# A change to a kernel

A Trainium2 kernel in Tile. Each change is traced through the code before it is run; then its result is given, and at the end why.

## The inputs

From the reference program:

~~~python
kernel_name = 'mk_seq_preln_d1_jaxref_r4_f75eec'
_drawn_inputs = setup_inputs
def setup_inputs(seed: int=0):
    np.random.seed(seed)
    _w = jnp.asarray
    def _L0_attn_setup():
        import jax, jax.numpy as jnp
        import numpy as np
        D_IN = 256
        D_OUT = 256
        key = jax.random.key(seed)
        kx, kq, kk, kv = jax.random.split(key, 4)
        x = jax.random.normal(kx, (4, 512, D_IN), dtype=jnp.float32)
        s = 1.0 / np.sqrt(D_IN)
        Wq = jax.random.uniform(kq, (D_IN, D_OUT), jnp.float32, -s, s)
        Wk = jax.random.uniform(kk, (D_IN, D_OUT), jnp.float32, -s, s)
        Wv = jax.random.uniform(kv, (D_IN, D_OUT), jnp.float32, -s, s)
        return {'x': x, 'Wq': Wq, 'Wk': Wk, 'Wv': Wv}
    _L0_attn_in = _L0_attn_setup()
    def _L0_ffn_setup():
        import jax, jax.numpy as jnp
        import numpy as np
        B, S, H = (2, 512, 256)
        E_ROUTED = 8
        TOP_K = 2
        I = 512
        key = jax.random.key(seed)
        ks = jax.random.split(key, 9)
        s = 0.02
        return {'x': jax.random.normal(ks[0], (B, S, H), dtype=jnp.float32), 'shared_gate': jax.random.normal(ks[1], (I, H), dtype=jnp.float32) * s, 'shared_up': jax.random.normal(ks[2], (I, H), dtype=jnp.float32) * s, 'shared_down': jax.random.normal(ks[3], (H, I), dtype=jnp.float32) * s, 'gate_w': jax.random.normal(ks[4], (E_ROUTED, H, I), dtype=jnp.float32) * s, 'up_w': jax.random.normal(ks[5], (E_ROUTED, H, I), dtype=jnp.float32) * s, 'down_w': jax.random.normal(ks[6], (E_ROUTED, I, H), dtype=jnp.float32) * s, 'router_w': jax.random.normal(ks[7], (E_ROUTED, H), dtype=jnp.float32) * s, 'routing_bias': jnp.zeros((E_ROUTED,), dtype=jnp.float32)}
    _L0_ffn_in = _L0_ffn_setup()
    _d = {'L0_attn_x': _L0_attn_in['x'], 'L0_attn_Wq': _L0_attn_in['Wq'], 'L0_attn_Wk': _L0_attn_in['Wk'], 'L0_attn_Wv': _L0_attn_in['Wv'], 'L0_ffn_shared_gate': _L0_ffn_in['shared_gate'], 'L0_ffn_shared_up': _L0_ffn_in['shared_up'], 'L0_ffn_shared_down': _L0_ffn_in['shared_down'], 'L0_ffn_gate_w': _L0_ffn_in['gate_w'], 'L0_ffn_up_w': _L0_ffn_in['up_w'], 'L0_ffn_down_w': _L0_ffn_in['down_w'], 'L0_ffn_router_w': _L0_ffn_in['router_w'], 'L0_ffn_routing_bias': _L0_ffn_in['routing_bias']}
    _x0 = _d['L0_attn_x']
    _d['L0_attn_x'] = jax.random.normal(jax.random.fold_in(jax.random.key(seed), 1), (8, 512, 256), dtype=_x0.dtype)
    del _x0
    return _d
def setup_inputs(seed=0):
    import zlib
    import numpy as np
    out = dict(_drawn_inputs(seed))
    spreads = {'L0_ffn_routing_bias': (0.0, 0.8)}
    factors = {'L0_ffn_gate_w': 3.398,
     'L0_ffn_up_w': 3.355,
     'L0_ffn_down_w': 3.355,
     'L0_ffn_router_w': 3.923,
     'L0_ffn_shared_gate': 2.858,
     'L0_ffn_shared_up': 2.692,
     'L0_ffn_shared_down': 2.703}
    for name, (base, spread) in spreads.items():
        noise = np.random.default_rng([zlib.crc32(name.encode()), seed]).standard_normal(out[name].shape)
        drawn = base * np.exp(spread * noise) if base else spread * noise
        out[name] = jnp.asarray(drawn.astype(out[name].dtype))
    for name, factor in factors.items():
        out[name] = (out[name] * factor).astype(out[name].dtype)
    return out
~~~

## The kernel

This version passes the check below.

~~~python
from contextlib import ExitStack
from functools import partial
import concourse.bass as bass
import concourse.tile as tile
from concourse import mybir
from concourse.bass import ds, ts
from concourse.masks import make_causal_mask, make_identity, make_upper_triangular
from concourse._compat import with_exitstack
F32 = mybir.dt.float32
I32 = mybir.dt.int32
AF = mybir.ActivationFunctionType
ALU = mybir.AluOpType
AX = mybir.AxisListType
PSUM = bass.MemoryType.PSUM
DRAM = bass.MemoryType.DRAM
P = 128
EPS = 1e-5
MASKED = -1e30
SYNC = mybir.DependencyInfo(mybir.DependencyClass.Sync, mybir.DependencyReason.DATA)
IN_TABLE = "the table's entries are worked out below from counts of tokens, and lie within these bounds for any counts"
@with_exitstack
def kernel_body(
    ctx: ExitStack,
    tc: tile.TileContext,
    x: bass.AP,
    wq: bass.AP,
    wk: bass.AP,
    wv: bass.AP,
    sh_gate: bass.AP,
    sh_up: bass.AP,
    sh_down: bass.AP,
    gate_w: bass.AP,
    up_w: bass.AP,
    down_w: bass.AP,
    router: bass.AP,
    r_bias: bass.AP,
    out: bass.AP,
):
    nc = tc.nc
    B, S, D = x.shape
    E, _, I = gate_w.shape
    TOP = 2
    NT = S // P
    ND = D // P
    NI = I // P
    NALL = B * NT
    T = B * S
    NS = (TOP * T + E * (P - 1)) // P
    OWN = T + P
    SPARE = NS - TOP * T // P
    PAIRS = (TOP * T // P - E) // 2
    REST = NS - 2 * PAIRS
    MEAN = TOP * T // P + E // 2 - PAIRS
    SURE = MEAN - 2
    END = PAIRS + REST
    ROWS = E * OWN + SPARE * P
    WD = NI * D
    WE = 2 * ND * I + WD
    W = D + 2
    Q = 32
    L = D * Q // P
    assert B == E, "each sequence's attention has one expert's down weights loaded beside it"
    EARLY = B // 2
    LATE = range(EARLY, B - 1)
    RS = 1.0 / D ** 0.5
    assert D == 256, "the scale of the scores is a power of two, so it goes into a weight exactly"
    const = ctx.enter_context(tc.tile_pool(name="const", bufs=1))
    keep = ctx.enter_context(tc.tile_pool(name="keep", bufs=1))
    small = ctx.enter_context(tc.tile_pool(name="small", bufs=4))
    dram = ctx.enter_context(tc.tile_pool(name="dram", bufs=1, space=DRAM))
    ps_t = ctx.enter_context(tc.tile_pool(name="ps_t", bufs=2, space=PSUM))
    ps_m = ctx.enter_context(tc.tile_pool(name="ps_m", bufs=4, space=PSUM))
    ps_o = ctx.enter_context(tc.tile_pool(name="ps_o", bufs=2, space=PSUM))
    rows_h = dram.tile([ROWS, W], F32, tag="rows_h", name="rows_h")
    rows_y = dram.tile([TOP * T + P, D], F32, tag="rows_y", name="rows_y")
    xn_d = {b: dram.tile([S, D], F32, tag=f"xnd{b}", name=f"xnd{b}") for b in range(2, B)}
    wv_sb = const.tile([P, ND, D], F32, tag="wv", name="wv_sb")
    w_qk = const.tile([P, ND, D], F32, tag="w_qk", name="w_qk")
    r_sb = const.tile([P, ND, P // NT], F32, tag="router", name="r_sb")
    nc.gpsimd.memset(r_sb, 0.0)
    bias_sb = const.tile([P, E], F32, tag="bias", name="bias_sb")
    ident = const.tile([P, P], F32, tag="ident", name="ident")
    make_identity(nc, ident)
    causal = const.tile([P, P], F32, tag="causal", name="causal")
    make_causal_mask(nc, causal, MASKED)
    minus_half = const.tile([P, NT], F32, tag="mhalf", name="minus_half")
    nc.gpsimd.memset(minus_half, -0.5)
    before = const.tile([P, P], F32, tag="before", name="before")
    make_upper_triangular(nc, before, 1.0, diag=False)
    ones = const.tile([P, P], F32, tag="ones", name="ones")
    nc.gpsimd.memset(ones, 1.0)
    order = const.tile([P, NT, E], F32, tag="order", name="order")
    base = const.tile([P, NT, E], F32, tag="base", name="base")
    for e in range(E):
        nc.gpsimd.memset(order[:, :, e : e + 1], float(E - e))
        nc.gpsimd.memset(base[:, :, e : e + 1], float(e * OWN))
    steps = const.tile([P, NALL], F32, tag="steps", name="steps")
    nc.gpsimd.iota(steps, pattern=[[P, NALL]], base=0, channel_multiplier=0,
                   allow_small_or_imprecise_dtypes=True)
    slot_no = const.tile([P, NS], F32, tag="slot_no", name="slot_no")
    nc.gpsimd.iota(slot_no, pattern=[[1, NS]], base=0, channel_multiplier=0,
                   allow_small_or_imprecise_dtypes=True)
    places = const.tile([P, NALL], F32, tag="places", name="places")
    nc.gpsimd.iota(places, pattern=[[TOP * P, NALL]], base=0, channel_multiplier=TOP,
                   allow_small_or_imprecise_dtypes=True)
    zeros = const.tile([P, W], F32, tag="zeros", name="zeros")
    nc.gpsimd.memset(zeros, 0.0)
    nc.gpsimd.memset(zeros[:, D : D + 1], -1.0)
    nc.gpsimd.iota(zeros[:, D + 1 : W], pattern=[[0, 1]], base=TOP * T, channel_multiplier=1,
                   allow_small_or_imprecise_dtypes=True)
    ready = []
    w_down = keep.tile([P, E * WD], F32, tag="w_down", name="w_down")
    w_sh = keep.tile([P, WE], F32, tag="w_sh", name="w_sh")
    total = [keep.tile([P, NT, D], F32, tag=f"total{b}", name=f"total{b}") for b in range(B)]
    shared = {b: keep.tile([P, NT, D], F32, tag=f"shared{b}", name=f"shared{b}") for b in range(B) if b not in LATE}
    hT_late = {b: keep.tile([P, ND, S], F32, tag=f"hTl{b}", name=f"hTl{b}") for b in LATE}
    def load_expert(dst, g, u, d):
        gu = ND * I
        nc.sync.dma_start(out=dst[:, :gu].rearrange("p (c i) -> p c i", c=ND), in_=g.rearrange("(c p) i -> p c i", p=P))
        nc.sync.dma_start(out=dst[:, gu : 2 * gu].rearrange("p (c i) -> p c i", c=ND), in_=u.rearrange("(c p) i -> p c i", p=P))
        return load_down(dst[:, 2 * gu :], d)
    def load_down(dst, d):
        return nc.sync.dma_start(out=dst.rearrange("p (c h) -> p c h", c=NI), in_=d.rearrange("(c p) h -> p c h", p=P))
    run = keep.tile([P, NT + 1, E], F32, tag="run", name="run")
    nc.gpsimd.memset(run, 0.0)
    hots = [keep.tile([P, NALL, E], F32, tag=f"hot{r}", name=f"hot{r}") for r in range(TOP)]
    tops = [keep.tile([P, NALL], F32, tag=f"top{r}", name=f"top{r}") for r in range(TOP)]
    def stats_of(mv, src, c):
        st = small.tile([P, 6], F32, tag="bnst", name="bnst")
        nc.vector.bn_stats(out=st, in_=src)
        nc.vector.bn_aggr(out=mv[:, c, :], in_=st)
    def rstd_of(rstd, mv):
        n = rstd.shape[1]
        var = small.tile([P, n], F32, tag=f"var{n}", name="var")
        nc.vector.tensor_scalar_add(var, mv[..., 1], EPS)
        return nc.gpsimd.tensor_tensor(out=rstd, in0=var, in1=minus_half[:, :n], op=ALU.pow).ins
    def lands(dma):
        dma = dma.ins
        tc.declare_no_dep(dma, group="dispatched", reason="every token and every blank has rows of its own")
        tc.add_to_no_dep_group("dispatched", dma)
        ready.append(dma)
    def plan_tiles(plan):
        pc = ps_o.tile([P, E], F32, tag="o", name="pc")
        nc.tensor.matmul(pc, lhsT=ones, rhs=run[:, NT, :], start=True, stop=True)
        count = plan.tile([P, E], F32, tag="count", name="count")
        nc.vector.tensor_copy(count, pc)
        blank = plan.tile([P, E], I32, tag="blank", name="blank")
        nc.vector.tensor_tensor(out=blank, in0=count, in1=base[:, 0, :], op=ALU.add)
        for e in range(E):
            row = nc.sync.value_load(blank[0:1, e : e + 1])
            row = nc.s_assert_within(row, e * OWN, e * OWN + T, skip_runtime_bounds_check_because=IN_TABLE)
            lands(nc.sync.dma_start(out=rows_h[ds(row, P), :], in_=zeros))
        more = plan.tile([P, E, NALL], F32, tag="more", name="more")
        nc.vector.tensor_tensor(
            out=more, in0=count.unsqueeze(2).to_broadcast([P, E, NALL]),
            in1=steps.unsqueeze(1).to_broadcast([P, E, NALL]), op=ALU.is_gt,
        )
        tiles = plan.tile([P, E], F32, tag="tiles", name="tiles")
        nc.vector.tensor_reduce(out=tiles, in_=more, axis=AX.X, op=ALU.add)
        pairs = plan.tile([P, E], F32, tag="pairs", name="pairs")
        nc.vector.tensor_reduce(out=pairs, in_=more[:, :, 1::2], axis=AX.X, op=ALU.add)
        pair_ends = plan.tile([P, E], F32, tag="pair_ends", name="pair_ends")
        nc.vector.tensor_tensor_scan(pair_ends, ones[:, :E], pairs, 0.0, ALU.mult, ALU.add)
        table = plan.tile([P, 3, PAIRS + REST], I32, tag="table", name="table")
        key = plan.tile([P, PAIRS + REST], F32, tag="key", name="key")
        def fill(at, n, rows, ends, weight, shift=0.0):
            past = plan.tile([P, n, E], F32, tag=f"past{n}", name="past")
            wide = [P, n, E]
            nc.vector.tensor_tensor(
                out=past, in0=ends.unsqueeze(1).to_broadcast(wide),
                in1=slot_no[:, :n].unsqueeze(2).to_broadcast(wide), op=ALU.is_le,
            )
            whose = plan.tile([P, n], F32, tag=f"whose{n}", name="whose")
            nc.vector.tensor_reduce(out=whose, in_=past, axis=AX.X, op=ALU.add)
            nc.vector.tensor_tensor(out=past, in0=past, in1=weight.unsqueeze(1).to_broadcast(wide), op=ALU.mult)
            first = plan.tile([P, n], F32, tag=f"first{n}", name="first")
            nc.vector.tensor_reduce(out=first, in_=past, axis=AX.X, op=ALU.add)
            nc.vector.scalar_tensor_tensor(
                out=first, in0=slot_no[:, :n], scalar=shift, in1=first, op0=ALU.add, op1=ALU.subtract
            )
            nc.vector.tensor_scalar(out=first, in0=first, scalar1=float(rows), scalar2=None, op0=ALU.mult)
            nc.vector.scalar_tensor_tensor(
                out=table[:, 0, ds(at, n)], in0=whose, scalar=float(OWN), in1=first, op0=ALU.mult, op1=ALU.add
            )
            for what, size in ((1, D), (2, WD)):
                nc.vector.tensor_scalar(
                    out=table[:, what, ds(at, n)], in0=whose, scalar1=float(E - 1), scalar2=float(size),
                    op0=ALU.min, op1=ALU.mult,
                )
            nc.vector.tensor_scalar(
                out=key[:, ds(at, n)], in0=whose, scalar1=-1.0, scalar2=float(E), op0=ALU.mult, op1=ALU.add
            )
        fill(0, PAIRS, 2 * P, pair_ends, pairs)
        upto = plan.tile([P, E + 1], F32, tag="upto", name="upto")
        nc.vector.memset(upto, 0.0)
        nc.vector.tensor_scalar(
            out=upto[:, 1:], in0=pair_ends, scalar1=float(PAIRS), scalar2=None, op0=ALU.min
        )
        taken = plan.tile([P, E + 1], F32, tag="taken", name="taken")
        nc.vector.memset(taken, 0.0)
        nc.vector.tensor_tensor(out=taken[:, :E], in0=upto[:, 1:], in1=upto[:, :E], op=ALU.subtract)
        nc.vector.tensor_scalar(out=taken, in0=taken, scalar1=2.0, scalar2=None, op0=ALU.mult)
        left = plan.tile([P, E], F32, tag="left", name="left")
        nc.vector.tensor_tensor(out=left, in0=tiles, in1=taken[:, :E], op=ALU.subtract)
        ends = plan.tile([P, E], F32, tag="ends", name="ends")
        nc.vector.tensor_tensor_scan(ends, ones[:, :E], left, 0.0, ALU.mult, ALU.add)
        used = plan.tile([P, 1], I32, tag="used", name="used")
        nc.vector.tensor_copy(used, ends[:, E - 1 : E])
        weight = plan.tile([P, E], F32, tag="weight", name="weight")
        nc.vector.tensor_tensor(out=weight, in0=tiles, in1=taken[:, 1:], op=ALU.subtract)
        fill(PAIRS, REST, P, ends, weight, taken[:, 0:1])
        both = plan.tile([P, NALL], F32, tag="both", name="both")
        nc.vector.tensor_tensor(out=both, in0=tops[0], in1=tops[1], op=ALU.add)
        nc.vector.reciprocal(both, both)
        for r in range(TOP):
            nc.vector.tensor_tensor(out=tops[r], in0=tops[r], in1=both, op=ALU.mult)
        return table, key, used
    with ExitStack() as first, ExitStack() as inner:
        beside = first.enter_context(tc.tile_pool(name="beside", bufs=2, side="right"))
        work = inner.enter_context(tc.tile_pool(name="work", bufs=2))
        def fold_qk():
            turned, loaded = [], []
            for n, w, queue in (("k", wk, nc.sync), ("q", wq, nc.scalar)):
                t = beside.tile([P, ND, D], F32, tag="hT", name=f"w{n}", bufs=3)
                asked = queue.dma_start(out=t, in_=w.rearrange("(p c) e -> p c e", c=ND))
                loaded.append(t)
            with tc.issue_after(asked.ins):
                nc.scalar.dma_start(out=wv_sb, in_=wv.rearrange("(p c) e -> p c e", c=ND))
            xb, _ = load_x(0)
            for n, t in zip("qk", loaded[::-1]):
                tT = work.tile([P, ND, D], F32, tag="qT", name=f"w{n}T")
                pt = ps_t.tile([P, ND, D], F32, tag="t", name="pt")
                for k in range(ND):
                    for c in range(ND):
                        begun = nc.tensor.transpose(pt[:, k, ts(c, P)], t[:, c, ts(k, P)], ident).ins
                nc.scalar.copy(tT, pt)
                turned.append(tT)
            wqT, wkT = turned
            for c in range(ND):
                pm = ps_m.tile([P, D], F32, tag="m", name="pm")
                for k in range(ND):
                    folded = nc.tensor.matmul(
                        pm, lhsT=wqT[:, k, ts(c, P)], rhs=wkT[:, k, :],
                        start=(k == 0), stop=(k == ND - 1),
                    )
                nc.scalar.activation(w_qk[:, c, :], pm, AF.Copy, scale=RS)
            return xb, begun, folded.ins
        def load_x(b):
            step = 1 if b == 0 else NT
            for c in range(0, NT, step):
                last = nc.sync.dma_start(
                    out=total[b][:, c : c + step, :],
                    in_=x[b, ds(c * P, step * P), :].rearrange("(c p) d -> p c d", p=P),
                )
            return total[b], last.ins
        def normalize(row, xb, c, mv, rstd):
            return nc.vector.tensor_scalar(
                out=row, in0=xb[:, c, :],
                scalar1=mv[:, c, 0:1], scalar2=rstd[:, c : c + 1],
                op0=ALU.subtract, op1=ALU.mult,
            )
        def turned(rows, dst):
            for k in range(ND):
                pt = ps_t.tile([P, S], F32, tag="t", name="pt")
                for c in range(NT):
                    nc.tensor.transpose(pt[:, ts(c, P)], rows[c][:, k, :], ident)
                nc.scalar.copy(dst[:, k, :], pt)
        def first_norm(xb, step=NT):
            mv = small.tile([P, NT, 2], F32, tag="mv", name="mv")
            rstd = small.tile([P, NT], F32, tag="rstd", name="rstd")
            for c in range(NT):
                stats_of(mv, xb[:, c, :], c)
                if c % step == step - 1:
                    rstd_of(rstd[:, c + 1 - step : c + 1], mv[:, c + 1 - step : c + 1, :])
            rows = work.tile([P, NT, D], F32, tag="xn", name="xn")
            for c in range(NT):
                normed = normalize(rows[:, c, :], xb, c, mv, rstd)
            return rows, normed.ins
        def turned_by_array(rows):
            xT = work.tile([P, ND, S], F32, tag="xT", name="xT")
            turned([rows[:, c, :].rearrange("p (l k) -> p k l", k=ND) for c in range(NT)], xT)
            return xT
        def sent_to_blocks(b, rows):
            nc.sync.dma_start(out=xn_d[b][:, :].rearrange("(c p) d -> p c d", p=P), in_=rows)
            blocks = work.tile([P, S // Q, L], F32, tag="blocks", name="blocks")
            for a in range(P // Q):
                nc.sync.dma_start(out=blocks[ts(a, Q)], in_=xn_d[b][:, ts(a, L)].rearrange("(s i) l -> i s l", i=Q))
            return blocks
        def turn_squares(xT, blocks, j):
            half = S // Q // 2
            nc.vector.transpose(
                out=xT[:, :, ts(j, S // 2)].rearrange("p k (s i) -> p k s i", i=Q),
                in_=blocks[:, ts(j, half), :].rearrange("p s (l k) -> p k s l", k=ND),
            )
        def project_q(xT, chunks=range(ND), qT=None):
            if qT is None:
                qT = work.tile([P, ND, S], F32, tag="qT", name="qT")
            for m in chunks:
                pm = ps_m.tile([P, S], F32, tag="m", name="pm")
                for k in range(ND):
                    nc.tensor.matmul(
                        pm, lhsT=w_qk[:, k, ts(m, P)], rhs=xT[:, k, :],
                        start=(k == 0), stop=(k == ND - 1),
                    )
                nc.scalar.copy(qT[:, m, :], pm)
            return qT
        def project_v(xT):
            v = work.tile([P, NT, D], F32, tag="v", name="v")
            for c in range(NT):
                pm = ps_m.tile([P, D], F32, tag="m", name="pm")
                for k in range(ND):
                    nc.tensor.matmul(
                        pm, lhsT=xT[:, k, ts(c, P)], rhs=wv_sb[:, k, :],
                        start=(k == 0), stop=(k == ND - 1),
                    )
                nc.vector.tensor_copy(v[:, c, :], pm)
            return v
        def scores(i, qT, xT):
            n = (i + 1) * P
            sc = ps_m.tile([P, S], F32, tag="m", name="sc")
            for k in range(ND):
                nc.tensor.matmul(
                    sc[:, :n], lhsT=qT[:, k, ts(i, P)], rhs=xT[:, k, :n],
                    start=(k == 0), stop=(k == ND - 1),
                )
            nc.vector.tensor_tensor(out=sc[:, ts(i, P)], in0=sc[:, ts(i, P)], in1=causal, op=ALU.add)
            top = small.tile([P, 1], F32, tag="top", name="top")
            nc.vector.tensor_reduce(out=top, in_=sc[:, :n], axis=AX.X, op=ALU.max, negate=True)
            ex = work.tile([P, S], F32, tag="ex", name="ex")
            tot = small.tile([P, 1], F32, tag="tot", name="tot")
            nc.scalar.activation(ex[:, :n], sc[:, :n], AF.Exp, bias=top, accum_out=tot)
            inv = small.tile([P, 1], F32, tag="inv", name="inv")
            nc.vector.reciprocal(inv, tot)
            return ex, inv
        marks = {}
        def attend(xb, i, ex, inv, v, mv, rstd, hn, meanwhile=None):
            n = (i + 1) * P
            pt = ps_t.tile([P, S], F32, tag="t", name="pt")
            for j in range(i + 1):
                nc.tensor.transpose(pt[:, ts(j, P)], ex[:, ts(j, P)], ident)
            exT = work.tile([P, S], F32, tag="exT", name="exT")
            marks["exT"] = nc.scalar.copy(exT[:, :n], pt[:, :n]).ins
            if meanwhile is not None:
                meanwhile()
            av = ps_o.tile([P, D], F32, tag="o", name="av")
            for j in range(i + 1):
                mixed = nc.tensor.matmul(
                    av, lhsT=exT[:, ts(j, P)], rhs=v[:, j, :], start=(j == 0), stop=(j == i)
                )
            summed = nc.vector.scalar_tensor_tensor(
                out=xb[:, i, :], in0=av, scalar=inv, in1=xb[:, i, :], op0=ALU.mult, op1=ALU.add
            )
            stats_of(mv, xb[:, i, :], i)
            power = rstd_of(rstd[:, i : i + 1], mv[:, i : i + 1, :])
            if i:
                with tc.issue_after(summed.ins):
                    normalize(hn[:, i - 1, :D], xb, i - 1, mv, rstd)
            return mixed.ins, summed.ins, power
        def route(b, hT, hn):
            lT = ps_o.tile([P, P], F32, tag="o", name="lT")
            for k in range(ND):
                for c in range(NT):
                    nc.tensor.matmul(
                        lT[ts(c, P // NT), :], lhsT=r_sb[:, k, :], rhs=hT[:, k, ts(c, P)],
                        start=(k == 0), stop=(k == ND - 1),
                    )
            logits = small.tile([P, P], F32, tag="logits", name="logits", bufs=2)
            nc.scalar.copy(logits, lT)
            pl = ps_o.tile([P, NT, P // NT], F32, tag="o", name="pl")
            nc.tensor.transpose(pl.rearrange("p c e -> p (c e)"), logits, ident)
            pl = pl[:, :, :E]
            wide = [P, NT, E]
            prob = small.tile(wide, F32, tag="prob", name="prob")
            nc.vector.tensor_tensor(out=prob, in0=pl, in1=bias_sb.unsqueeze(1).to_broadcast(wide), op=ALU.add)
            nc.scalar.activation(prob, prob, AF.Exp, scale=-1.0)
            nc.vector.tensor_scalar_add(prob, prob, 1.0)
            nc.vector.reciprocal(prob, prob)
            here = ts(b, NT)
            for r in range(TOP):
                top, hot = tops[r][:, here], hots[r][:, here, :]
                nc.vector.tensor_reduce(out=top, in_=prob, axis=AX.X, op=ALU.max)
                nc.vector.tensor_tensor(
                    out=hot, in0=prob, in1=top.unsqueeze(2).to_broadcast(wide), op=ALU.is_equal
                )
                nc.vector.tensor_tensor(out=hot, in0=hot, in1=order, op=ALU.mult)
                win = small.tile([P, NT], F32, tag="win", name="win")
                nc.vector.tensor_reduce(out=win, in_=hot, axis=AX.X, op=ALU.max)
                nc.vector.tensor_tensor(
                    out=hot, in0=order, in1=win.unsqueeze(2).to_broadcast(wide), op=ALU.is_equal
                )
                if r == 0:
                    nc.vector.tensor_copy(hn[:, :, D], win)
                    nc.vector.scalar_tensor_tensor(
                        out=prob, in0=hot, scalar=-2.0, in1=prob, op0=ALU.mult, op1=ALU.add
                    )
            mask = small.tile(wide, F32, tag="mask", name="mask")
            nc.vector.tensor_tensor(out=mask, in0=hots[0][:, here, :], in1=hots[1][:, here, :], op=ALU.add)
            if b:
                nc.vector.tensor_copy(run[:, 0, :], run[:, NT, :])
            for c in range(NT):
                marks["run"] = nc.vector.tensor_tensor(
                    out=run[:, c + 1, :], in0=run[:, c, :], in1=mask[:, c, :], op=ALU.add
                ).ins
            return mask
        def places_of(b, mask):
            here, wide = ts(b, NT), [P, NT, E]
            pp = ps_o.tile(wide, F32, tag="o", name="pp")
            nc.tensor.matmul(pp, lhsT=before, rhs=mask, start=True, stop=False)
            nc.tensor.matmul(pp, lhsT=ones, rhs=run[:, :NT, :], start=False, stop=True)
            place = small.tile(wide, F32, tag="place", name="place")
            nc.vector.tensor_tensor(out=place, in0=pp, in1=base, op=ALU.add)
            at = small.tile([P, TOP, NT], I32, tag="at", name="at")
            for r in range(TOP):
                pick = small.tile(wide, F32, tag="pick", name="pick")
                nc.vector.tensor_tensor(out=pick, in0=place, in1=hots[r][:, here, :], op=ALU.mult)
                slot = small.tile([P, NT], F32, tag="slot", name="slot")
                nc.vector.tensor_reduce(out=slot, in_=pick, axis=AX.X, op=ALU.add)
                nc.vector.tensor_copy(at[:, r, :], slot)
            return at
        def dispatch(at, hn, c):
            for r in range(TOP):
                lands(nc.gpsimd.indirect_dma_start(
                    out=rows_h[:, :], out_offset=bass.IndirectOffsetOnAxis(ap=at[:, r, c : c + 1], axis=0),
                    in_=hn[:, c, :], in_offset=None,
                ))
        def shared_beside(b, half, hT, midway=None):
            n = S // 2
            at = ds(half * n, n)
            gu = ND * I
            hid = beside.tile([P, NI, n], F32, tag="hid", name="hid", bufs=1)
            for m in range(NI):
                pg = ps_m.tile([P, 2, n], F32, tag="m", name="pg")
                for w in range(2):
                    for k in range(ND):
                        nc.tensor.matmul(
                            pg[:, w, :], lhsT=w_sh[:, ds(w * gu + k * I + m * P, P)], rhs=hT[:, k, at],
                            start=(k == 0), stop=(k == ND - 1),
                        )
                sg = beside.tile([P, n], F32, tag="sg", name="sg")
                nc.scalar.activation(sg, pg[:, 0, :], AF.Tanh, scale=0.5)
                nc.vector.scalar_tensor_tensor(
                    out=sg, in0=sg, scalar=1.0, in1=pg[:, 0, :], op0=ALU.add, op1=ALU.mult
                )
                nc.vector.tensor_tensor(out=hid[:, m, :], in0=pg[:, 1, :], in1=sg, op=ALU.mult)
            for j in range(n // P):
                if j == 1 and midway is not None:
                    midway()
                po = ps_o.tile([P, D], F32, tag="o", name="po")
                for m in range(NI):
                    nc.tensor.matmul(
                        po, lhsT=hid[:, m, ts(j, P)], rhs=w_sh[:, ds(2 * gu + m * D, D)],
                        start=(m == 0), stop=(m == NI - 1),
                    )
                nc.scalar.activation(shared[b][:, half * (n // P) + j, :], po, AF.Copy, scale=0.5)
        xb, begun, folded = fold_qk()
        rows, normed = first_norm(xb, step=1)
        with tc.issue_after(folded):
            xT = turned_by_array(rows)
        _, queued = load_x(1)
        tc.add_manual_dep(queued, begun.name, SYNC, reason="the first transfers have the queues to themselves")
        v = project_v(xT)
        qT = project_q(xT)
        blocks = {}
        with tc.issue_after(queued):
            queued = load_expert(w_sh, sh_gate, sh_up, sh_down).ins
        with tc.issue_after(queued):
            _, queued = load_x(2)
        waiting = []
        sc, sent, to_send, placed = scores(0, qT, xT), None, [], None
        for b in range(B):
            xb, ahead_T = total[b], None
            if b == 0:
                with tc.issue_after(normed):
                    rows, _ = first_norm(total[1])
                    ahead_T = turned_by_array(rows)
            elif b + 1 < B:
                ahead_T = work.tile([P, ND, S], F32, tag="xT", name="xT")
                turn_squares(ahead_T, blocks[b + 1], 0)
            if b + 3 < B:
                with tc.issue_after(queued):
                    _, queued = load_x(b + 3)
            if b and b + 2 < B:
                with tc.issue_after(marks["run"]):
                    rows, _ = first_norm(total[b + 2])
                blocks[b + 2] = sent_to_blocks(b + 2, rows)
            with tc.issue_after(queued):
                queued = load_down(w_down[:, ts(b, WD)], down_w[b]).ins
            if b == 0:
                for s in range(SPARE):
                    with tc.issue_after(queued):
                        ready.append(nc.sync.dma_start(out=rows_h[ds(E * OWN + s * P, P), :], in_=zeros).ins)
            mv = small.tile([P, NT, 2], F32, tag="mv2", name="mv2")
            rstd = small.tile([P, NT], F32, tag="rstd2", name="rstd2")
            hn = beside.tile([P, NT, W], F32, tag="hn", name="hn")
            for i in range(NT):
                if i + 1 < NT:
                    ahead = scores(i + 1, qT, xT)
                elif b + 1 < B:
                    qT = project_q(ahead_T, range(1))
                    rest = partial(project_q, ahead_T, range(1, ND), qT)
                mixed, summed, power = attend(
                    xb, i, *sc, v, mv, rstd, hn, rest if i == NT - 1 and ahead_T is not None else None
                )
                sc = ahead
                if i == 0 and b + 1 in blocks:
                    with tc.issue_after(summed):
                        turn_squares(ahead_T, blocks[b + 1], 1)
                if b == i == 0:
                    with tc.issue_after(marks["exT"]):
                        nc.scalar.dma_start(out=r_sb[:, :, :E], in_=router.rearrange("(c p) e -> p c e", p=P))
                        nc.scalar.dma_start(out=bias_sb, in_=r_bias.to_broadcast([P, E]))
                    with tc.issue_after(summed):
                        rows, _ = first_norm(total[2])
                    blocks[2] = sent_to_blocks(2, rows)
                if i == 0:
                    with tc.issue_after(summed):
                        nc.vector.tensor_copy(hn[:, :, D + 1], places[:, ts(b, NT)])
                if i == 2 and placed is not None:
                    placed()
                for _ in range(-(-len(to_send) // (NT - i))):
                    with tc.issue_after(power):
                        dispatch(*sent, to_send.pop(0))
            if ahead_T is not None:
                with tc.issue_after(mixed):
                    sc = scores(0, qT, ahead_T)
                    v = project_v(ahead_T)
            hT = hT_late[b] if b in LATE else beside.tile([P, ND, S], F32, tag="hT", name="hT", bufs=3)
            normalize(hn[:, NT - 1, :D], xb, NT - 1, mv, rstd)
            turned([hn[:, c, :D].rearrange("p (k l) -> p k l", k=ND) for c in range(NT)], hT)
            mask = route(b, hT, hn)
            def place(b=b, mask=mask, hn=hn):
                nonlocal sent, to_send, placed
                sent, to_send, placed = (places_of(b, mask), hn), list(range(NT)), None
            placed = place
            if b not in LATE:
                waiting += [(b, 0, hT), (b, 1, hT)]
            if b + 1 < B:
                if b + 2 < B:
                    shared_beside(*waiting.pop(0), midway=placed)
                xT = ahead_T
        placed()
        for c in to_send:
            dispatch(*sent, c)
        inner.close()
        table, key, used = plan_tiles(ctx.enter_context(tc.tile_pool(name="plan", bufs=1, reuse_waits="tile")))
        while waiting:
            shared_beside(*waiting.pop(0))
    gu = ND * I
    with tc.tile_pool(name="routed", bufs=2, reuse_waits="tile") as routed:
        last = []
        def fetch_w(t):
            e = nc.scalar.value_load(table[0:1, 1, t : t + 1])
            e = nc.s_assert_within(e, 0, (E - 1) * D, skip_runtime_bounds_check_because=IN_TABLE)
            w = routed.tile([P, 2, ND, I], F32, tag="w", name="w", bufs=5)
            for i, some in enumerate((gate_w, up_w)):
                at = some.rearrange("e d i -> (e d) i")[ds(e, D), :]
                nc.scalar.dma_start(out=w[:, i], in_=at.rearrange("(p c) i -> p c i", c=ND))
            return w
        def fetch(t, w=None):
            n = 2 if t < PAIRS else 1
            row = nc.sync.value_load(table[0:1, 0, t : t + 1])
            row = nc.s_assert_within(row, 0, ROWS - n * P, skip_runtime_bounds_check_because=IN_TABLE)
            h = routed.tile([P, 2 * P // Q, L], F32, tag="h", name="h", bufs=5)
            tail = routed.tile([P, 2, W - D], F32, tag="tail", name="tail", bufs=5)
            dmas = [
                nc.sync.dma_start(
                    out=h[ts(a, Q), : n * P // Q, :],
                    in_=rows_h[ds(row, n * P), ts(a, L)].rearrange("(b i) l -> i b l", i=Q),
                ) for a in range(P // Q)
            ]
            dmas.append(nc.sync.dma_start(
                out=tail[:, :n, :], in_=rows_h[ds(row, n * P), D:].rearrange("(j p) w -> p j w", p=P)
            ))
            if t == 0:
                for dma in dmas:
                    for other in ready:
                        tc.add_manual_dep(dma.ins, other.name, SYNC, reason="every dispatched row")
            if w is None:
                w = fetch_w(t)
            return dmas[-1].ins, (h, tail, w)
        def turn(t, h, hT=None):
            n = 2 if t < PAIRS else 1
            if hT is None:
                hT = routed.tile([P, 2 * D], F32, tag="hTt", name="hTt")
            b = n * P // Q
            nc.vector.transpose(
                out=hT[:, : n * D].rearrange("p (k b i) -> p k b i", k=ND, b=b),
                in_=h[:, :b, :].rearrange("p b (j k) -> p k b j", k=ND),
            )
            return hT
        def down_of(t):
            w = nc.tensor.value_load(table[0:1, 2, t : t + 1])
            return nc.s_assert_within(w, 0, (E - 1) * WD, skip_runtime_bounds_check_because=IN_TABLE)
        def gated(pg, pu, hid):
            sg = routed.tile([P, I], F32, tag="sgt", name="sgt")
            nc.scalar.activation(sg, pg, AF.Silu)
            return nc.vector.tensor_tensor(out=hid, in0=pu, in1=sg, op=ALU.mult).ins
        def pair_up(w, hT):
            hid = routed.tile([P, NI, 2 * P], F32, tag="hidp", name="hidp")
            some = I // (2 * P)
            for m0 in range(0, NI, some):
                pg = ps_m.tile([P, some, 2 * P], F32, tag="m", name="pg")
                pu = ps_m.tile([P, some, 2 * P], F32, tag="m", name="pu")
                for i, dst in enumerate((pg, pu)):
                    for m in range(some):
                        for k in range(ND):
                            nc.tensor.matmul(
                                dst[:, m, :], lhsT=w[:, i, k, ts(m0 + m, P)],
                                rhs=hT[:, ts(k, 2 * P)], start=(k == 0), stop=(k == ND - 1),
                            )
                product = gated(pg, pu, hid[:, m0 : m0 + some, :])
            return hid, product
        def expert_up(w, hT, hid):
            pg = ps_m.tile([P, I], F32, tag="m", name="pg")
            pu = ps_m.tile([P, I], F32, tag="m", name="pu")
            for i, dst in enumerate((pg, pu)):
                for k in range(ND):
                    nc.tensor.matmul(
                        dst, lhsT=hT[:, ts(k, P)], rhs=w[:, i, k, :],
                        start=(k == 0), stop=(k == ND - 1),
                    )
            return gated(pg, pu, hid)
        def place_of(t, tail, to=None):
            n = 2 if t < PAIRS else 1
            if to is None:
                to = routed.tile([P, 2], I32, tag="to", name="to", bufs=8)
            nc.vector.scalar_tensor_tensor(
                out=to[:, :n], in0=tail[:, :n, 0], scalar=key[:, t : t + 1], in1=tail[:, :n, 1],
                op0=ALU.is_equal, op1=ALU.add,
            )
            return to
        def turn_hidden(hid):
            pt = ps_t.tile([P, I], F32, tag="t", name="pt")
            for m in range(NI):
                nc.tensor.transpose(pt[:, ts(m, P)], hid[:, ts(m, P)], ident)
            hidT = routed.tile([P, NI, P], F32, tag="hidT", name="hidT")
            nc.vector.tensor_copy(hidT.rearrange("p m c -> p (m c)"), pt)
            return hidT
        def expert_down(to, t, hidT, n=1):
            w = down_of(t)
            for j in range(n):
                po = ps_o.tile([P, D], F32, tag="o", name="po")
                for m in range(NI):
                    nc.tensor.matmul(
                        po, lhsT=hidT[:, m, ts(j, P)], rhs=w_down[:, ds(w + m * D, D)],
                        start=(m == 0), stop=(m == NI - 1),
                    )
                y = routed.tile([P, D], F32, tag="y", name="y", bufs=3)
                nc.scalar.copy(y, po)
                nc.gpsimd.indirect_dma_start(
                    out=rows_y[:, :], out_offset=bass.IndirectOffsetOnAxis(ap=to[:, j : j + 1], axis=0),
                    in_=y, in_offset=None,
                )
        AHEAD = 3
        weights = [fetch_w(t) for t in range(AHEAD)]
        opening, item = fetch(0, weights[0])
        items = [item]
        with tc.issue_after(opening):
            items += [fetch(t, weights[t])[1] for t in range(1, AHEAD)]
        hT = turn(0, items[0][0])
        pending = None
        kept_T = [routed.tile([P, D], F32, tag=f"kT{i}", name=f"kT{i}", bufs=1) for i in range(2)]
        kept_hid = [routed.tile([P, I], F32, tag=f"khid{i}", name=f"khid{i}", bufs=1) for i in range(2)]
        kept_to = {t: routed.tile([P, 2], I32, tag=f"kto{t}", name=f"kto{t}", bufs=1) for t in range(PAIRS, MEAN + 1)}
        for t in range(SURE):
            if t + AHEAD <= MEAN:
                with tc.issue_after(opening):
                    items.append(fetch(t + AHEAD)[1])
            h, tail, w = items[t]
            if t < PAIRS:
                hid, product = pair_up(w, hT)
            else:
                hid = kept_hid[t % 2]
                product = expert_up(w, hT, hid)
            with tc.issue_after(product):
                to = place_of(t, tail, kept_to.get(t))
                if t % 3 == 2 and t // 3 in shared:
                    b = t // 3
                    nc.vector.tensor_tensor(out=total[b], in0=total[b], in1=shared[b], op=ALU.add)
            hT = turn(t + 1, items[t + 1][0], kept_T[(t + 1) % 2] if t + 1 >= PAIRS else None)
            if pending is not None:
                expert_down(*pending)
            if t < PAIRS:
                pending = (to, t, hid, 2)
            else:
                pending = (to, t, turn_hidden(hid) if t + 1 < SURE else hid)
        for t in range(SURE, MEAN + 1):
            with tc.issue_after(product):
                place_of(t, items[t][1], kept_to[t])
        tiles = nc.values_load(
            used[0:1, 0:1], min_val=TOP * T // P - 2 * PAIRS, max_val=REST, skip_runtime_bounds_check_because=IN_TABLE
        )
        def go_on(t, pending):
            with tc.If(tiles > t - PAIRS) as another:
                to, last, hid = pending
                hidT = turn_hidden(hid)
                for s in range(t, END if t == MEAN else t + 1):
                    if MEAN <= s < END - 1:
                        items.append(fetch(s + 1)[1])
                    now = to, last, hidT
                    (h, tail, w), hid, last = items[s], kept_hid[s % 2], s
                    expert_up(w, kept_T[s % 2], hid)
                    to = kept_to[s] if s <= MEAN else place_of(s, tail)
                    if s + 1 < END:
                        turn(s + 1, items[s + 1][0], kept_T[(s + 1) % 2])
                    expert_down(*now)
                    if t == MEAN:
                        hidT = turn_hidden(hid)
                if t < MEAN:
                    go_on(t + 1, (to, last, hid))
                else:
                    expert_down(to, last, hidT)
            with another.Else():
                to, last, hid = pending
                expert_down(to, last, turn_hidden(hid))
        go_on(SURE, pending)
    final = ctx.enter_context(tc.tile_pool(name="final", bufs=2, reuse_waits="tile"))
    def hidden(b, sums_between=0):
        hT = hT_late[b]
        hid = final.tile([P, NI, S], F32, tag="hidl", name="hidl")
        for m in range(NI):
            pg = ps_m.tile([P, S], F32, tag="m", name="pg")
            pu = ps_m.tile([P, S], F32, tag="m", name="pu")
            for dst, off in ((pg, 0), (pu, gu)):
                for k in range(ND):
                    nc.tensor.matmul(
                        dst, lhsT=w_sh[:, ds(off + k * I + m * P, P)], rhs=hT[:, k, :],
                        start=(k == 0), stop=(k == ND - 1),
                    )
            sg = final.tile([P, S], F32, tag="sgl", name="sgl")
            nc.scalar.activation(sg, pg, AF.Silu)
            product = nc.vector.tensor_tensor(out=hid[:, m, :], in0=pu, in1=sg, op=ALU.mult)
            with tc.issue_after(product.ins):
                add_up(NT if b == LATE[0] and m == NI - 2 else sums_between)
        return hid
    done = [b for b in range(B) if b not in LATE]
    early = [(b, c) for b in done for c in range(NT)]
    before_next = [2 * NI + NT, NI, len(early) - 3 * NI - NT]
    line = []
    for j, b in enumerate(LATE):
        line += [(b, c) for c in range(NT)]
        line += early[sum(before_next[:j]) : sum(before_next[: j + 1])]
    summed = [0]
    YL = 7
    loaded = {}
    def load_y(i):
        if i < len(line):
            b, c = line[i]
            n = b * NT + c
            loaded[i] = final.tile([P, TOP, D], F32, tag="yl", name="yl", bufs=YL)
            nc.sync.dma_start(
                out=loaded[i], in_=rows_y[ds(n * TOP * P, TOP * P), :].rearrange("(p s) d -> p s d", s=TOP)
            )
    def store(b, c):
        nc.sync.dma_start(out=out[b, ts(c, P), :], in_=total[b][:, c, :])
    def add_y(i):
        b, c = line[i]
        n = b * NT + c
        for r in range(TOP):
            nc.vector.scalar_tensor_tensor(
                out=total[b][:, c, :], in0=loaded[i][:, TOP - 1 - r, :], scalar=tops[r][:, n : n + 1],
                in1=total[b][:, c, :], op0=ALU.mult, op1=ALU.add,
            )
        load_y(i + YL)
        if b not in LATE:
            store(b, c)
    def add_up(count):
        for _ in range(count):
            if summed[0] < len(line):
                add_y(summed[0])
                summed[0] += 1
    def down(b, hid, sums_between):
        for c in range(NT):
            po = ps_o.tile([P, D], F32, tag="o", name="po")
            for m in range(NI):
                nc.tensor.matmul(
                    po, lhsT=hid[:, m, ts(c, P)], rhs=w_sh[:, ds(2 * gu + m * D, D)],
                    start=(m == 0), stop=(m == NI - 1),
                )
            part = po
            if b != LATE[-1]:
                part = final.tile([P, D], F32, tag="part", name="part")
                nc.scalar.copy(part, po)
            nc.vector.tensor_tensor(out=total[b][:, c, :], in0=part, in1=total[b][:, c, :], op=ALU.add)
            store(b, c)
            add_up(sums_between)
    for i in range(YL):
        load_y(i)
    hid = hidden(LATE[0])
    for j, b in enumerate(LATE):
        if b == LATE[-1]:
            add_up(len(line))
        ahead = hidden(b + 1, 2) if b + 1 in LATE else None
        down(b, hid, j + 1)
        hid = ahead
def kernel(**inputs):
    import numpy as _np
    import concourse.bacc as _bacc
    import concourse.tile as _tile
    from concourse import mybir as _mybir
    from concourse.bass_utils import run_bass_kernel_spmd as _run
    given = {k: _np.asarray(v) for k, v in inputs.items()}
    laid = {
        "x": given["L0_attn_x"],
        "wq": given["L0_attn_Wq"],
        "wk": given["L0_attn_Wk"],
        "wv": given["L0_attn_Wv"],
        "sh_gate": given["L0_ffn_shared_gate"].T,
        "sh_up": given["L0_ffn_shared_up"].T,
        "sh_down": given["L0_ffn_shared_down"].T,
        "gate_w": given["L0_ffn_gate_w"],
        "up_w": given["L0_ffn_up_w"],
        "down_w": given["L0_ffn_down_w"],
        "router": given["L0_ffn_router_w"].T,
        "r_bias": given["L0_ffn_routing_bias"].reshape(1, -1),
    }
    nc = _bacc.Bacc("TRN2", target_bir_lowering=False, num_devices=1)
    arrays, args = {}, []
    for name, a in laid.items():
        a = _np.ascontiguousarray(a)
        arrays[f"in_{name}_dram"] = a
        args.append(nc.dram_tensor(f"in_{name}_dram", a.shape, _mybir.dt.from_np(a.dtype), kind="ExternalInput").ap())
    out = nc.dram_tensor("out_0_dram", given["L0_attn_x"].shape, F32, kind="ExternalOutput").ap()
    with _tile.TileContext(nc) as tc:
        kernel_body(tc, *args, out)
    r = _run(nc, [arrays], core_ids=[0])
    return r.results[0]["out_0_dram"]
~~~

## The check

Each version is built for the chip and then run in the instruction-level simulator with its race detector on. The run must end, and the outputs must be finite and agree with the reference within bounds. A version can fail by a data race, a semaphore race, a deadlock, NaN or inf, wrong values, a read of memory that it has not written, or a refusal by the build. The simulator fills memory that was never written with NaN and refuses most reads of bytes that still belong to an earlier tile. Tile gives a tile its slot at its first write; tiles of one tag take their slots in the order in which the code first writes them, while other ready work may be reordered; a deadlock over slots is found when the kernel is built. The race detector takes semaphore waits and drains, with what follows from them, as order. Queue order serves between TensorE's matmuls and transposes, except in the row-tile case below; on another engine it does not order a compute instruction's write after an earlier compute instruction's read, whatever the distance. It also counts as data races, when nothing orders them, two engines on one PSUM bank and 32-partition quadrant, reads included; two matmuls from different row tiles of one tiling mode into one bank and quadrant; and two Pool instructions in which different Q7 cores both read or both write the same 16 partitions, the cores being counted from each operand's start partition. A wait on an engine's compute instruction covers its earlier compute instructions. Most reads of SBUF or PSUM bytes last written under another tensor's name are refused, padding included.

## Change 1, to the kernel above

~~~diff
--- before.py
+++ after.py
@@ -112,7 +112,6 @@
     w_down = keep.tile([P, E * WD], F32, tag="w_down", name="w_down")
     w_sh = keep.tile([P, WE], F32, tag="w_sh", name="w_sh")
     total = [keep.tile([P, NT, D], F32, tag=f"total{b}", name=f"total{b}") for b in range(B)]
-    shared = {b: keep.tile([P, NT, D], F32, tag=f"shared{b}", name=f"shared{b}") for b in range(B) if b not in LATE}
     hT_late = {b: keep.tile([P, ND, S], F32, tag=f"hTl{b}", name=f"hTl{b}") for b in LATE}
     def load_expert(dst, g, u, d):
         gu = ND * I
@@ -428,6 +427,7 @@
             at = ds(half * n, n)
             gu = ND * I
             hid = beside.tile([P, NI, n], F32, tag="hid", name="hid", bufs=1)
+            sh = beside.tile([P, n // P, D], F32, tag="sh", name="sh")
             for m in range(NI):
                 pg = ps_m.tile([P, 2, n], F32, tag="m", name="pg")
                 for w in range(2):
@@ -451,7 +451,9 @@
                         po, lhsT=hid[:, m, ts(j, P)], rhs=w_sh[:, ds(2 * gu + m * D, D)],
                         start=(m == 0), stop=(m == NI - 1),
                     )
-                nc.scalar.activation(shared[b][:, half * (n // P) + j, :], po, AF.Copy, scale=0.5)
+                nc.scalar.activation(sh[:, j, :], po, AF.Copy, scale=0.5)
+            mine = total[b][:, ts(half, n // P), :]
+            return partial(nc.vector.tensor_tensor, out=mine, in0=mine, in1=sh, op=ALU.add)
         xb, begun, folded = fold_qk()
         rows, normed = first_norm(xb, step=1)
         with tc.issue_after(folded):
@@ -465,7 +467,7 @@
             queued = load_expert(w_sh, sh_gate, sh_up, sh_down).ins
         with tc.issue_after(queued):
             _, queued = load_x(2)
-        waiting = []
+        waiting, added = [], None
         sc, sent, to_send, placed = scores(0, qT, xT), None, [], None
         for b in range(B):
             xb, ahead_T = total[b], None
@@ -515,6 +517,10 @@
                 if i == 0:
                     with tc.issue_after(summed):
                         nc.vector.tensor_copy(hn[:, :, D + 1], places[:, ts(b, NT)])
+                if i == 1 and added is not None:
+                    with tc.issue_after(summed):
+                        added()
+                    added = None
                 if i == 2 and placed is not None:
                     placed()
                 for _ in range(-(-len(to_send) // (NT - i))):
@@ -536,7 +542,7 @@
                 waiting += [(b, 0, hT), (b, 1, hT)]
             if b + 1 < B:
                 if b + 2 < B:
-                    shared_beside(*waiting.pop(0), midway=placed)
+                    added = shared_beside(*waiting.pop(0), midway=placed)
                 xT = ahead_T
         placed()
         for c in to_send:
@@ -544,14 +550,14 @@
         inner.close()
         table, key, used = plan_tiles(ctx.enter_context(tc.tile_pool(name="plan", bufs=1, reuse_waits="tile")))
         while waiting:
-            shared_beside(*waiting.pop(0))
+            shared_beside(*waiting.pop(0))()
     gu = ND * I
     with tc.tile_pool(name="routed", bufs=2, reuse_waits="tile") as routed:
         last = []
         def fetch_w(t):
             e = nc.scalar.value_load(table[0:1, 1, t : t + 1])
             e = nc.s_assert_within(e, 0, (E - 1) * D, skip_runtime_bounds_check_because=IN_TABLE)
-            w = routed.tile([P, 2, ND, I], F32, tag="w", name="w", bufs=5)
+            w = routed.tile([P, 2, ND, I], F32, tag="w", name="w", bufs=4)
             for i, some in enumerate((gate_w, up_w)):
                 at = some.rearrange("e d i -> (e d) i")[ds(e, D), :]
                 nc.scalar.dma_start(out=w[:, i], in_=at.rearrange("(p c) i -> p c i", c=ND))
@@ -560,7 +566,7 @@
             n = 2 if t < PAIRS else 1
             row = nc.sync.value_load(table[0:1, 0, t : t + 1])
             row = nc.s_assert_within(row, 0, ROWS - n * P, skip_runtime_bounds_check_because=IN_TABLE)
-            h = routed.tile([P, 2 * P // Q, L], F32, tag="h", name="h", bufs=5)
+            h = routed.tile([P, 2 * P // Q, L], F32, tag="h", name="h", bufs=4)
             tail = routed.tile([P, 2, W - D], F32, tag="tail", name="tail", bufs=5)
             dmas = [
                 nc.sync.dma_start(
@@ -674,9 +680,6 @@
                 product = expert_up(w, hT, hid)
             with tc.issue_after(product):
                 to = place_of(t, tail, kept_to.get(t))
-                if t % 3 == 2 and t // 3 in shared:
-                    b = t // 3
-                    nc.vector.tensor_tensor(out=total[b], in0=total[b], in1=shared[b], op=ALU.add)
             hT = turn(t + 1, items[t + 1][0], kept_T[(t + 1) % 2] if t + 1 >= PAIRS else None)
             if pending is not None:
                 expert_down(*pending)
~~~

### Trace

1. The hunks in order:
   - Hunk 1 drops `shared` from `keep`: five tiles of [128, 4, 256] fp32.
   - Hunk 2 adds `sh` = [P, n // P, D] = [128, 2, 256] to `beside` (default bufs=2).
   - Hunk 3 sends the scaled `po` to `sh[:, j, :]` and returns a `partial` that adds `sh` to `total[b][:, ts(half, 2), :]`.
   - Hunk 4 initialises `added`.
   - Hunk 5 calls `added()` at i == 1 under `tc.issue_after(summed)`.
   - Hunk 6 stores the partial in `added`.
   - Hunk 7 calls the partial at once in the tail loop, and lowers tag `w` from 5 to 4 buffers.
   - Hunk 8 lowers tag `h` from 5 to 4; `tail` stays at 5.
   - Hunk 9 removes the former adds in the routed loop.

2. Constants: B = 8, NT = 4, ND = 2, NI = 4, E = 8, T = 4096. LATE = 4, 5, 6. NS = 9208 // 128 = 71, SPARE = 7, PAIRS = (64 - 8) // 2 = 28, REST = 71 - 56 = 15, MEAN = 64 + 4 - 28 = 40, SURE = 38, END = 43.

3. Does any name still refer to `shared`? Its uses were the activation, the removed routed add and the definition. `shared_beside` is another name, and `done` is built from LATE. No stale name remains.

4. Is every half added exactly once? `waiting` receives both halves of 0, 1, 2, 3 and 7.
   - At b = 0 it pops (0,0), at b = 1 (0,1), at b = 2 (1,0), at b = 3 (1,1), at b = 4 (2,0) and at b = 5 (2,1).
   - Each partial is kept in `added` and called at i == 1 of the next b; the last runs at b = 6, then `added = None`. At b = 6 and 7 the condition `b + 2 < B` fails, so nothing is overwritten uncalled.
   - The tail loop takes (3,0), (3,1), (7,0), (7,1) and calls each at once.

   Ten halves, ten adds.

5. Is the add legal and of matching shape? `ts(half, n // P)` with n = 256 gives chunks 0:2 or 2:4, so `mine` is [128, 2, 256], as is `sh`. Both operands are fp32 in SBUF and start at partition 0. Both j slices of `sh` are written by `nc.scalar.activation(sh[:, j, :], po, ...)` before the partial is made. No unwritten byte is read.

6. Can the add reach `total` too early? For (0,0) it comes in b = 1, after `normalize(hn[:, NT - 1, :D], xb, ...)` of b = 0, the last use of the pre-shared residual. For (7,0) it follows the last attention and its normalize. The later readers are `add_y` and `store`, which want the shared part included. Tile tracks the tile accesses and emits the waits. The removed adds took no needed wait with them: `final` still depends on `total` itself.

7. Can tag `sh` starve? There are two slots. The tile of iteration b is written at the end of b and read at i == 1 of b + 1, before the next `sh` is written. In the tail loop each is read before the following call. `issue_after(summed)` only places one VectorE add behind another VectorE instruction already traced. There is no cycle here.

8. Space: `keep` loses 5 × 4096 = 20480 bytes per partition and `beside` gains 2 × 2048 = 4096. `routed` loses 8192 for `w` and 2048 for `h`. Every phase shrinks, so no sum is needed.

9. Tag `h` with four slots. In trip t, `fetch(t + AHEAD)` allocates h[t+3], while h[t] was already turned in trip t - 1. At t = 0 the tiles are 0..3, filling four slots. At t = 1, h[4] takes the slot of h[0], turned before the loop. At t = 37, h[40] takes the slot of h[36], and `turn(38)` runs in that same trip, unconditionally. Inside the Ifs, h[41] takes the slot of h[37] and h[42] that of h[38]. Both were last read outside every If. This tag closes.

10. Tag `w` in the straight loop. At t = 0 tiles 0..3 are live. At t = 1, w[4] takes the slot of w[0], read by `pair_up` in trip 0. At t = 37, w[40] takes the slot of w[36], read in trip 36. The window is exactly four, and no cycle appears before the conditional part.

11. Tag `w` in `go_on`. After trip 37 the slots hold w[37], w[38], w[39], w[40]; only w[37] has been fully read. `with tc.If(tiles > t - PAIRS)` opens at t = 38, and its body runs `expert_up(w, ...)` on w[38]. Nested inside is t = 39 with w[39], and nested again t = 40, where `for s in range(t, END ...)` covers 40, 41, 42.
    - At s = 40, `MEAN <= s < END - 1` holds and `fetch(41)` takes the slot of w[37], last read outside the Ifs.
    - At s = 41, `fetch(42)` needs the slot of w[38].

12. When is w[38] released? It is allocated before the first If, and its only reader lies in the taken branch at t = 38; the `Else` never reads it. If the release must hold for both branches, it stands after the outermost If/Else. But w[42] is written inside that If, two levels down. Then `fetch(42)` waits for a slot that frees only after the block containing `fetch(42)` ends, which is a cycle over slots found at the build.

13. Would the former count meet the same cycle? With five slots, w[36]..w[40] are held before the Ifs. w[41] takes the slot of w[36] and w[42] that of w[37], both read unconditionally in trips 36 and 37. So five is three tiles carried into the Ifs plus two fetched inside them, and no outer tile read inside an If has to be freed there.

14. Do other tiles show a release inside a branch for a tile allocated outside? `kept_T` and `kept_hid` have bufs=1 and are rewritten as the same tile rather than reallocated; each tile of `kept_to` has bufs=1 too and is written once. `hidT`, `sgt`, `y` and the PSUM tiles used in the branches are allocated and last read in the same block. The printed code nowhere relies on freeing an outer tile inside a branch. A builder that places a release right after the last reader would let w[42] through; no printed line decides that placement, so some doubt remains.

15. Ranking: the moved shared add is sound in count, order, shape and slots. Tag `h` closes because `turn(38)` precedes the Ifs. The one fault is tag `w` at four buffers: `fetch(42)`, inside the nested Ifs, reuses the slot of w[38], allocated outside and read within. It does not depend on the data, since the blocks are always built. The forecast is a slot deadlock reported at the build.

Verdict before the run: it deadlocks (chance of passing: 36 in 100).

### Result

The version deadlocked.

~~~text
DeadlockException: Deadlock detected!
Tile w_5401 (needed by I-5352, BassTileConditionalBlock from kernel.py::697) is waiting for a slot of tag 'w' (without tag= or offset=, a tile's tag is its name) of pool 'routed' (bufs=4); only 3 of that tag's slots are held (by w_5198, w_5242, w_5286), but this control-flow block can't start until as many are free as its body uses.
If the tiles on a line above must be live at the same time, raise bufs= for their tag or give some of them another tag.
  line 827, in kernel: with _tile.TileContext(nc) as tc:
~~~

## Trying a fix

Steps 11 to 13 found this fault. Tag `w` has 4 slots; the 3 held by `w_5198`, `w_5242` and `w_5286` are the tiles of 38, 39 and 40. The block writes tiles 41 and 42, so it needs 3 + 2 = 5 slots.

~~~diff
--- before.py
+++ after.py
@@ -558,5 +558,5 @@
             e = nc.scalar.value_load(table[0:1, 1, t : t + 1])
             e = nc.s_assert_within(e, 0, (E - 1) * D, skip_runtime_bounds_check_because=IN_TABLE)
-            w = routed.tile([P, 2, ND, I], F32, tag="w", name="w", bufs=4)
+            w = routed.tile([P, 2, ND, I], F32, tag="w", name="w", bufs=5)
             for i, some in enumerate((gate_w, up_w)):
                 at = some.rearrange("e d i -> (e d) i")[ds(e, D), :]
~~~

Five slots leave two free beside the three carried into the If. Tag `h` closes at four: `turn(38)` ends before the block, so only tiles 39 and 40 are carried and 41 and 42 fit. The extra 8192 bytes per partition lie within the 20480 that `keep` lost, and `routed` stays 2048 below its former size. A fault hidden behind the build is the remaining risk; the moved adds look ordered and complete. Chance of passing: 92 in 100.

The patched version passed the check.

The run confirms that five `w` slots let the build finish and that the whole version passes the check, though it was not run on a chip. The moved adds and `h` at four passed with it, but no run tested either alone. The patch cures the fault for the check. It gives up only the cut of `w`, 8192 bytes per partition; `shared` stays out of `keep`, and no other tag needs mending.

## Why change 1 failed

The message gives the deciding rule: beside the slots that its own tiles already hold, this conditional block must find enough slots of the tag free for the other tiles that its body uses, nested blocks included. Slots whose last readers lie in the block are not free by then. Before the change, `bufs=5` in `fetch_w` met this count exactly. Tag `h` keeps to it at four, with `h[39]` and `h[40]` held and two more fetched.

On a chip. The build stops while the instructions are being ordered, so no program exists and nothing reaches a chip.

The trace in hindsight. Steps 11 to 13 decided it, by the right tag and the count of three carried plus two fetched. Step 12 misplaces the wait in "`fetch(42)` waits for a slot": by the message the conditional block itself waits, before its body starts. Step 14 left open whether a release right after the last reader would let `w[42]` through. The message shows `w_5198`, tile 38, still held while the block waits. The closing of `h` in step 9 also holds under the block-start rule, and the patched version passed with `h` at four.

To carry over. When the buffers of a tag are reduced and tiles of it are first written inside a Tile conditional, count the tiles from outside that are still held when the block starts, because the block or later code reads them; add the tiles of the tag that the whole nested body first writes, and compare the sum with `bufs`. A sum above `bufs` need not fail where no slot of the tag is held from outside: `hidT` has two slots and is written more often than that in the nested body.
